# A change to a kernel

A Trainium2 kernel in Tile. Each change is traced through the code before it is run; then its result is given, and at the end why.

## The inputs

From the reference program:

~~~python
kernel_name = 'mk_seq_preln_d2_jaxref_r4_53f6dd'
~~~

The reference program's inputs, by name, type and shape:

~~~text
L0_attn_x: float32 [4, 1024, 256]
L0_attn_ln_w: float32 [256]
L0_attn_ln_b: float32 [256]
L0_attn_Wi: float32 [64, 256]
L0_attn_bi: float32 [64]
L0_attn_Wf: float32 [64, 256]
L0_attn_bf: float32 [64]
L0_attn_Wz: float32 [64, 256]
L0_attn_bz: float32 [64]
L0_attn_Wo: float32 [64, 256]
L0_attn_bo: float32 [64]
L0_attn_Wp: float32 [256, 64]
L0_attn_bp: float32 [256]
L0_ffn_w12: float32 [8, 1024, 256]
L0_ffn_w3: float32 [8, 256, 512]
L0_ffn_gate_w: float32 [8, 256]
L1_attn_Q: float32 [64, 256, 16]
L1_attn_K: float32 [64, 256, 16]
L1_attn_V: float32 [64, 256, 16]
L1_attn_W: float32 [256, 64, 16]
L1_ffn_gate_w: bfloat16 [32, 256]
L1_ffn_bias: float32 [32]
L1_ffn_W1: bfloat16 [32, 256, 128]
L1_ffn_W3: bfloat16 [32, 256, 128]
L1_ffn_W2: bfloat16 [32, 128, 256]
L1_ffn_sw1: bfloat16 [128, 256]
L1_ffn_sw3: bfloat16 [128, 256]
L1_ffn_sw2: bfloat16 [256, 128]
~~~

## The kernel

This version passes the check below. Parts that the changes do not touch are left out, as marked.

~~~python
from contextlib import ExitStack
import concourse.bass as bass
import concourse.tile as tile
from concourse import mybir
from concourse._compat import with_exitstack
from concourse.masks import make_identity
F32 = mybir.dt.float32
BF16 = mybir.dt.bfloat16
I32 = mybir.dt.int32
AF = mybir.ActivationFunctionType
ALU = mybir.AluOpType
AX = mybir.AxisListType
PSUM = bass.MemoryType.PSUM
DRAM = bass.MemoryType.DRAM
P = 128
B, S, D = 4, 1024, 256
NC_ = D // P
NT = S // P
TT = B * NT
EPS = 1e-5
N0 = 64
E0, H0, K0 = 8, 512, 2
QROWS = B * S + P
NQ_A = -(-(B * S - E0 * (P - 1)) // P)
NQ_1 = (B * S + E0 * (P - 1)) // P
NQT = (B * S * K0 + E0 * (P - 1)) // P
NH, DH = 16, 64
E1, I1, K1 = 32, 128, 4
CAP = 2 * (2 * 512) * K1 // E1
# ... lines 30 to 32 left out
LOWEST = -3.0e38
# ... lines 34 to 60 left out
):
    nc = tc.nc
    const = ctx.enter_context(tc.tile_pool(name="const", bufs=1))
# ... lines 64 to 68 left out
    xtp = ctx.enter_context(tc.tile_pool(name="xT", bufs=2))
# ... lines 70 to 72 left out
        for hf in range(2):
# ... lines 74 to 76 left out
    ident = const.tile([P, P], F32, name="ident")
    make_identity(nc, ident)
    eps_t = const.tile([P, 1], F32, name="eps_t")
    nc.gpsimd.memset(eps_t, EPS)
    lower = const.tile([P, P], F32, name="lower0")
# ... lines 82 to 86 left out
    ones = const.tile([P, P], F32, name="ones0")
# ... lines 88 to 90 left out
        nc.scalar.activation(r, var, AF.Sqrt, bias=eps_t)
# ... lines 92 to 94 left out
        mv = pool.tile([P, NT, 2], F32, name=f"mv_{name}", tag="ln_mv")
        for i in range(NT):
            st = pool.tile([P, 6], F32, name=f"st_{name}_{i}", tag="ln_st")
# ... lines 98 to 100 left out
    def normalized_T(pool, ps_pool, ps_tag, b, mv, r, name, evacuate, keep=None, bufs=None):
# ... lines 102 to 108 left out
                xn = pool.tile([P, D], F32, name=f"xn_{name}_{i}", tag="ln_xn", bufs=bufs)
# ... lines 110 to 120 left out
    xTs = {}
    def l3_prepare(b, sm, ps, tag, bufs):
        nm = f"l3_{b}"
        mv, r = ln_stats(sm, b, nm)
        xT = xtp.tile([P, NC_, S], F32, name=f"l3_xT{b}", tag="xT")
        normalized_T(
            sm, ps, tag, b, mv, r, nm,
            lambda c, t0, pt: nc.vector.tensor_copy(xT[:, c, t0 : t0 + 512], pt), bufs=bufs,
        )
        return xT
# ... lines 131 to 136 left out
    with ExitStack() as ph:
        wff = ph.enter_context(tc.tile_pool(name="w_ffn", bufs=1))
        rt = ph.enter_context(tc.tile_pool(name="l2_route", bufs=1))
        mid = ph.enter_context(tc.tile_pool(name="l2_mid", bufs=2))
        sm = ph.enter_context(tc.tile_pool(name="l2_small", bufs=2))
        ps_t = ph.enter_context(tc.tile_pool(name="l2_pst", bufs=2, space=PSUM))
        ps_h = ph.enter_context(tc.tile_pool(name="l2_psh", bufs=1, space=PSUM))
        ps_y = ph.enter_context(tc.tile_pool(name="l2_psy", bufs=1, space=PSUM))
# ... lines 145 to 147 left out
        NU = NT
        HT0 = NT // 2
        HS = S // 2
# ... lines 151 to 185 left out
        slots = rt.tile([P, TT, E0], F32, name="slots0")
# ... lines 187 to 204 left out
                st = sm.tile([P, 6], F32, name=f"st_{name}_{b}_{i}", tag="st", bufs=4)
# ... lines 206 to 219 left out
                    xn = sm.tile([P, D + 2], F32, name=f"xn_{name}_{b}_{i}", tag="xn", bufs=4)[:, :D]
# ... lines 221 to 249 left out
            xT = xtp.tile([P, 2, NC_, HS], F32, name=f"l1_xT{u}", tag="xT")
# ... lines 251 to 319 left out
        def l2_route(u):
# ... lines 321 to 324 left out
            xT = xtp.tile([P, 2, NC_, HS], F32, name=f"l2_xT{u}", tag="xT")
# ... lines 326 to 348 left out
            run = sm.tile([P, NU + 1, E0], F32, name=f"run_{u}", tag="run")
# ... lines 350 to 356 left out
            pp = ps_t.tile([P, NU, E0], F32, name=f"pos_{u}", tag="t")
# ... lines 358 to 390 left out
        def l2_count(pn, op, name):
            n = 2 * NU + 1 if op == ALU.is_le else 4 * NU
            first = 1 if op == ALU.is_le else 0
            more = sm.tile([P, D + 2], F32, name=f"more_{name}", tag="xn", bufs=4)
            more = more[:, : E0 * (n - first)].rearrange("p (e n) -> p e n", e=E0)
# ... lines 396 to 414 left out
        def l2_tiles(cum, shifts, base, skip, n, name):
# ... lines 416 to 428 left out
            step = rt.tile([P, 2, ns * E0], F32, name=f"step_{name}")
# ... lines 430 to 483 left out
        def l2_load(t, src, n):
            xg = mid.tile([P, D + 2], F32, name=f"xg0_{t}", tag="xg", bufs=5)
            row0 = nc.values_load(
                src, engines=[mybir.EngineType.SP], min_val=0, max_val=E0 * QROWS,
# ... lines 488 to 492 left out
            for before in sent[n - LAG : n]:
                wait_for(i, before.name, "rows of the queue")
            return xg
        def l2_rows_T(t, xg, bank):
# ... lines 497 to 499 left out
            pt = bank[:, 0].rearrange("p (c m) -> p c m", c=NC_)
# ... lines 501 to 506 left out
        def l2_hidden(t, xgT, src):
            e = nc.values_load(
                src, engines=[mybir.EngineType.PE], min_val=0, max_val=E0 - 1,
# ... lines 510 to 520 left out
            hid = mid.tile([P, H0], F32, name=f"hid0_{t}", tag="hid")
# ... lines 522 to 524 left out
        def l2_hidden_T(t, hid):
            pt = ps_h.tile([P, H0 // P, P], F32, name=f"phT_{t}", tag="ht")
# ... lines 527 to 531 left out
        def l2_out(t, hidT, e, py):
# ... lines 533 to 537 left out
            ys = mid.tile([P, D], F32, name=f"ys0_{t}", tag="ys", bufs=4)
# ... lines 539 to 543 left out
        def l2_experts(tiles, behind):
# ... lines 545 to 550 left out
            for t in range(n + 2):
# ... lines 552 to 557 left out
                if t == T_LATE:
                    mixer.close()
                    late.append(ph.enter_context(tc.tile_pool(name="l2_psl", bufs=2, space=PSUM)))
                bank = ps_y.tile([P, 2, D], F32, name=f"pxy_{t}", tag="y")
                if t >= 2:
                    py = bank[:, 1]
                    if t >= T_LATE:
                        py = late[0].tile([P, D], F32, name=f"py_{t}", tag="py")
# ... lines 566 to 569 left out
        def l2_take(u, n, back_i, col, rows, behind_inst, pool, tag):
            b, i = tiles_of(u)[n]
            ygs = []
            for k in range(K0):
# ... lines 574 to 580 left out
                if k == 0:
                    wait_for(gather, behind_inst.name, "two gathers a step")
                ygs.append(yg)
            def add():
# ... lines 585 to 629 left out
        half = (NQT - NQ_A) // 2
        listed.append(l2_tiles(cumB, [shB1, shB2], NQ_A, 0, half, "B"))
# ... lines 632 to 644 left out
        tiles = [
# ... lines 646 to 649 left out
        with tc.manual_schedule(engines={mybir.EngineType.PE}):
            l2_experts(tiles, behind)
        later = [
# ... lines 653 to 655 left out
    l4 = ctx.enter_context(tc.tile_pool(name="l4", bufs=1, side="right"))
    l4s = ctx.enter_context(tc.tile_pool(name="l4_small", bufs=1, side="right"))
# ... lines 658 to 661 left out
    sw1_t = l4.tile([P, NC_, I1], F32, name="sw1_t")
    nc.gpsimd.dma_start(out=sw1_t, in_=s_w1)
    sw3_t = l4.tile([P, NC_, I1], F32, name="sw3_t")
    nc.gpsimd.dma_start(out=sw3_t, in_=s_w3)
    sw2_t = l4.tile([P, D], F32, name="sw2_t")
# ... lines 667 to 669 left out
    def l4_iota(name, n, step, base, channel):
        ti = l4s.tile([P, n], I32, name=f"{name}_i", tag=f"iota{n}")
        nc.gpsimd.iota(ti, pattern=[[step, n]], base=base, channel_multiplier=channel)
# ... lines 673 to 679 left out
    for b in range(B):
        nc.vector.tensor_copy(x[b][:, :, XP - 1], tok4[:, b * NT : (b + 1) * NT])
    zeros1 = l4s.tile([P, 512], F32, name="zeros1", tag="shid", bufs=2)[:, :XP]
# ... lines 683 to 690 left out
    class Scatters:
        LAG = 8
        def __init__(self, out, bound):
            self.out, self.bound, self.sent = out, bound, []
        def __call__(self, idx, src):
            i = nc.gpsimd.indirect_dma_start(
                out=self.out, out_offset=bass.IndirectOffsetOnAxis(ap=idx, axis=0),
                in_=src, in_offset=None, bounds_check=self.bound, oob_is_err=False,
            ).ins
            for before in self.sent[-self.LAG + 1 :]:
                tc.declare_no_dep(i, before, reason="different rows")
            if len(self.sent) >= self.LAG:
                wait_for(i, self.sent[-self.LAG].name, "lag")
            self.sent.append(i)
        def wait(self, i):
            for before in self.sent[-self.LAG :]:
                wait_for(i, before.name, "rows")
    to_slots = Scatters(xs_d, NSLOT - 1)
# ... lines 709 to 714 stand in the diff
        half = slice(h * HT, (h + 1) * HT)
        for i in range(h * HT, (h + 1) * HT):
# ... lines 717 to 749 stand in the diff
            selx[:, :, :E1], score, bias1_t.unsqueeze(1).to_broadcast([P, HT, E1])
        )
        top = l4s.tile([P, HT, 8], F32, name=f"top_{nm}", tag="top1")
# ... lines 753 to 758 stand in the diff
        mask = l4s.tile([P, HT, E1], F32, name=f"mask_{nm}", tag="mask1")
        nc.vector.tensor_scalar(mask, rep[:, :, :E1], LOWEST, None, ALU.is_equal)
        run = l4s.tile([P, HT + 1, E1], F32, name=f"run_{nm}", tag="run1", bufs=2)
        if runs1:
            nc.vector.tensor_copy(run[:, 0, :], runs1[-1][:, HT, :])
        else:
            nc.vector.memset(run[:, 0, :], 0.0)
# ... lines 766 to 774 stand in the diff
        nc.vector.scalar_tensor_tensor(free, pp, float(CAP), mask, ALU.is_lt, ALU.mult)
        nc.vector.tensor_mul(slot, slot, free)
        srt = l4s.tile([P, HT, 8], F32, name=f"srt_{nm}", tag="srt1")
        for q in range(HT):
            nc.vector.max(srt[:, q, :], slot[:, q, :])
        srt = srt[:, :, :K1]
        nc.vector.tensor_copy(x[b][:, half, D + 2 : D + 2 + K1], srt)
        none = l4s.tile([P, HT, K1], F32, name=f"none_{nm}", tag="none1")
        nc.vector.tensor_scalar(none, srt, 0.0, float(NSLOT + 1), ALU.is_equal, ALU.mult)
        nc.vector.tensor_add(none, none, srt)
        row = l4s.tile([P, HT, K1], I32, name=f"row_{nm}", tag="row1")
        nc.vector.tensor_scalar(row, none, 1.0, None, ALU.subtract)
# ... lines 787 to 792 stand in the diff
        nc.vector.tensor_scalar_max(gsum, gsum, 1e-12)
        nc.vector.reciprocal(gsum, gsum)
        nc.vector.tensor_mul(score, score, gsum.unsqueeze(2).to_broadcast([P, HT, E1]))
        for k in range(K1):
            eq = l4s.tile([P, HT, E1], F32, name=f"eq_{nm}_{k}", tag="eq1")
            nc.vector.tensor_tensor(
                eq, slot, srt[:, :, k : k + 1].to_broadcast([P, HT, E1]), ALU.is_equal
            )
            nc.vector.tensor_mul(eq, eq, score)
# ... lines 802 to 834 stand in the diff
        nc.vector.tensor_copy(ident_b, ident)
        mask = wat.tile([P, HT * P], F32, name="mask_a")
        nc.gpsimd.memset(mask, 0.0)
        nc.gpsimd.affine_select(
            out=mask[:, 3 * P :], in_=mask[:, 3 * P :], compare_op=ALU.is_ge, fill=-MASKED, base=0,
            pattern=[[-1, P]], channel_multiplier=1,
        )
        NW = NT * 6
        sel_i = sm.tile([NW, NT, 2, 3], I32, name="sel_i", tag="sel_i", bufs=1)
        nc.gpsimd.iota(sel_i, pattern=[[6, NT], [1, 2], [2, 3]], base=0, channel_multiplier=-1)
        sel_z = sm.tile([NW, NT, 2, 3], F32, name="sel_z", tag="sel_z", bufs=1)
        nc.vector.tensor_scalar(sel_z, sel_i, 0.0, None, ALU.is_equal)
        sel_r = sm.tile([NW, NT, 2], F32, name="sel_r", tag="sel_r", bufs=1)
        nc.vector.tensor_reduce(sel_r, sel_z, AX.X, ALU.add)
        sel = wat.tile([NW, NT, 2, DH], BF16, name="sel")
        nc.vector.tensor_copy(sel, sel_r.unsqueeze(3).to_broadcast([NW, NT, 2, DH]))
        wq_t = wat.tile([P, NC_, NH * DH], F32, name="wq_t")
        wk_t = wat.tile([P, NC_, NH * DH], F32, name="wk_t")
        wv_t = wat.tile([P, NC_, NH * DH], F32, name="wv_t")
        for cols in (slice(0, P), slice(P, NH * DH)):
            for w, src in ((wq_t, w_q), (wk_t, w_k), (wv_t, w_v)):
# ... lines 856 to 1047 stand in the diff
        mid = ph.enter_context(tc.tile_pool(name="l4_mid", bufs=2))
        ps_t = ph.enter_context(tc.tile_pool(name="l4_pst", bufs=2, space=PSUM))
        ps_h = ph.enter_context(tc.tile_pool(name="l4_psh", bufs=2, space=PSUM))
        ps_y = ph.enter_context(tc.tile_pool(name="l4_psy", bufs=2, space=PSUM))
        def l4_weights(g):
            es = slice(8 * g, 8 * g + 8)
            tiles = []
            for nm, src, shape in (
                ("w1", e_w1, [P, 8, NC_, I1]), ("w3", e_w3, [P, 8, NC_, I1]), ("w2", e_w2, [P, 8, D])
            ):
                w = wmo.tile(shape, F32, name=f"{nm}_g{g}", tag=f"{nm}_g")
                nc.gpsimd.dma_start(out=w, in_=src[:, es])
                tiles.append(w)
            return tiles
        ew = {g: l4_weights(g) for g in range(3)}
        xs_view = xs_d.rearrange("(e c p) w -> e p c w", c=CAP // P, p=P)
        def l4_load(e):
            xg = mid.tile([P, 2, XP], F32, name=f"xg_{e}", tag="xg", bufs=4)
            to_slots.wait(nc.sync.dma_start(out=xg, in_=xs_view[e]).ins)
            return xg
        def l4_rows_T(e, xg):
            for s in range(2):
                nc.vector.tensor_scalar(
                    xg[:, s, :D], xg[:, s, :D], xg[:, s, D : D + 1], xg[:, s, D + 1 : D + 2],
                    ALU.subtract, ALU.mult,
                )
            eq = mid.tile([P, 2, K1], F32, name=f"heq_{e}", tag="heq")
# ... lines 1075 to 1079 left out
            to = mid.tile([P, 2], F32, name=f"to_{e}", tag="to")
            nc.vector.tensor_reduce(to, eq, AX.X, ALU.add)
            to_i = mid.tile([P, 2], I32, name=f"to_i_{e}", tag="to_i", bufs=4)
            nc.vector.scalar_tensor_tensor(to_i, to, float(FAR), xg[:, :, XP - 1], ALU.add, ALU.add)
            pt = ps_t.tile([P, NC_, CAP], F32, name=f"ptg_{e}", tag="t")
            for c in range(NC_):
                for s in range(2):
                    nc.tensor.transpose(
                        pt[:, c, s * P : (s + 1) * P], xg[:, s, c * P : (c + 1) * P], ident
                    )
            xgT = mid.tile([P, NC_, CAP], F32, name=f"xgT_{e}", tag="xgT")
            nc.scalar.copy(xgT, pt)
            return xgT, to_i
        def l4_hidden(e, xgT):
            w1g, w3g, _ = ew[e // 8]
            p1 = ps_h.tile([P, CAP], F32, name=f"e1_{e}", tag="h1")
            p3 = ps_h.tile([P, CAP], F32, name=f"e3_{e}", tag="h3")
            for w, pq in ((w1g, p1), (w3g, p3)):
# ... lines 1098 to 1101 left out
            hid = mid.tile([P, CAP], F32, name=f"eh_{e}", tag="ehid")
            nc.scalar.activation(hid, p1, AF.Silu)
            nc.vector.tensor_mul(hid, hid, p3)
            return hid
        def l4_out(e, hid, to_i):
            py = ps_y.tile([P, 2, D], F32, name=f"ey_{e}", tag="y")
            for s in range(2):
                nc.tensor.matmul(
                    py[:, s, :], hid[:, s * P : (s + 1) * P], ew[e // 8][2][:, e % 8, :],
                    start=True, stop=True,
                )
            ys = mid.tile([P, 2, D], F32, name=f"ys_{e}", tag="ys", bufs=4)
            nc.scalar.copy(ys, py)
            for s in range(2):
                to_tokens(to_i[:, s : s + 1], ys[:, s, :])
        AHEAD = 3
        xgs = {e: l4_load(e) for e in range(AHEAD)}
        rows = {0: l4_rows_T(0, xgs.pop(0))}
        hids = {}
        for e in range(E1 + 1):
            if e + AHEAD < E1:
                xgs[e + AHEAD] = l4_load(e + AHEAD)
            if e < E1:
                xgT, to_i = rows.pop(e)
                hids[e] = l4_hidden(e, xgT), to_i
            if e + 1 < E1:
                rows[e + 1] = l4_rows_T(e + 1, xgs.pop(e + 1))
            if e >= 1:
                l4_out(e - 1, *hids.pop(e - 1))
# ... lines 1131 to 1137 stand in the diff
            to_tokens.wait(
                nc.sync.dma_start(out=yg, in_=yt_rows[t]).ins
            )
            for k in range(K1):
                nc.vector.scalar_tensor_tensor(
                    x[b][:, i, :D], yg[:, k, :], gates1[:, t, k : k + 1], x[b][:, i, :D],
                    ALU.mult, ALU.add,
                )
            nc.scalar.dma_start(out=out_view[b][:, i, :], in_=x[b][:, i, :D])
def _layout(inputs):
    import numpy as np
# ... lines 1149 to 1152 left out
    arrays = {
# ... lines 1154 to 1162 left out
        "w_q": chunks(g["L1_attn_Q"].transpose(1, 2, 0).reshape(D, NH * DH)),
        "w_k": chunks(g["L1_attn_K"].transpose(1, 2, 0).reshape(D, NH * DH)),
        "w_v": chunks(g["L1_attn_V"].transpose(1, 2, 0).reshape(D, NH * DH)),
# ... lines 1166 to 1190 left out
~~~

## The check

Each version is built for the chip and then run in the instruction-level simulator with its race detector on. The run must end, and the outputs must be finite and agree with the reference within bounds. A version can fail by a data race, a semaphore race, a deadlock, NaN or inf, wrong values, a read of memory that it has not written, or a refusal by the build. The simulator fills memory that was never written with NaN and refuses most reads of bytes that still belong to an earlier tile. Tile gives a tile its slot at its first write; tiles of one tag take their slots in the order in which the code first writes them, while other ready work may be reordered; a deadlock over slots is found when the kernel is built. The race detector takes semaphore waits and drains, with what follows from them, as order. Queue order serves between TensorE's matmuls and transposes, except in the row-tile case below; on another engine it does not order a compute instruction's write after an earlier compute instruction's read, whatever the distance. It also counts as data races, when nothing orders them, two engines on one PSUM bank and 32-partition quadrant, reads included; two matmuls from different row tiles of one tiling mode into one bank and quadrant; and two Pool instructions in which different Q7 cores both read or both write the same 16 partitions, the cores being counted from each operand's start partition. A wait on an engine's compute instruction covers its earlier compute instructions. Most reads of SBUF or PSUM bytes last written under another tensor's name are refused, padding included.

## Change 1, to the kernel above

~~~diff
--- before.py
+++ after.py
@@ -709,6 +709,19 @@
     to_tokens = Scatters(yt_d, B * S * K1 - 1)
     runs1 = []
     hid1 = {}
+    def rstd_pieces(var, name):
+        v = l4s.tile([P, NT], F32, name=f"v_{name}", tag="rs_v")[:, : var.shape[-1]]
+        nc.vector.tensor_scalar(v, var, EPS, None, ALU.add)
+        nc.vector.tensor_scalar(var, v, -0.5, None, ALU.pow)
+        t = l4s.tile([P, NT], F32, name=f"t_{name}", tag="rs_t")[:, : var.shape[-1]]
+        nc.vector.tensor_mul(t, var, var)
+        nc.vector.tensor_mul(t, t, v)
+        nc.vector.tensor_scalar(t, t, -0.5, 1.5, ALU.mult, ALU.add)
+        nc.vector.tensor_mul(var, var, t)
+    def mm2(out, lhsT, rhs, start, stop):
+        for par in range(2):
+            r = slice(par * DH, (par + 1) * DH)
+            nc.tensor.matmul(out[r], lhsT[:, r], rhs, start=start, stop=stop)
     def l4_route(b, h, sm, ps, tag):
         nm = f"l4_{b}_{h}"
         HT = NT // 2
@@ -717,33 +730,40 @@
             st = l4s.tile([P, 6], F32, name=f"st_{nm}_{i}", tag="st1")
             nc.vector.bn_stats(st, x[b][:, i, :D])
             nc.vector.bn_aggr(x[b][:, i, D : D + 2], st)
-        r = l4s.tile([P, HT], F32, name=f"r_{nm}", tag="r1")
-        nc.scalar.activation(r, x[b][:, half, D + 1], AF.Sqrt, bias=eps_t)
-        nc.vector.reciprocal(x[b][:, half, D + 1], r)
-        pts = [ps.tile([P, 512], F32, name=f"pt_{nm}_{c}", tag=tag) for c in range(NC_)]
+            if i % 2:
+                yield "dve"
+        rstd_pieces(x[b][:, half, D + 1], nm)
+        xns = []
         for i in range(h * HT, (h + 1) * HT):
             xn = sm.tile([P, D], F32, name=f"xn_{nm}_{i}", tag="ln_xn", bufs=4)
             nc.vector.tensor_scalar(
                 xn, x[b][:, i, :D], x[b][:, i, D : D + 1], x[b][:, i, D + 1 : D + 2],
                 ALU.subtract, ALU.mult,
             )
-            for c in range(NC_):
-                q = i % HT
-                nc.tensor.transpose(
-                    pts[c][:, q * P : (q + 1) * P], xn[:, c * P : (c + 1) * P], ident
-                )
+            xns.append(xn)
         xT = l4s.tile([P, NC_, 512], F32, name=f"xT_{nm}", tag="xT1")
         for c in range(NC_):
-            nc.scalar.copy(xT[:, c, :], pts[c])
+            yield "pe"
+            pt = ps.tile([P, 512], F32, name=f"pt_{nm}_{c}", tag=tag)
+            for q in range(HT):
+                nc.tensor.transpose(
+                    pt[:, q * P : (q + 1) * P], xns[q][:, c * P : (c + 1) * P], ident
+                )
+            yield "post"
+            nc.scalar.copy(xT[:, c, :], pt)
+        yield "pe"
         pl = ps.tile([P, HT, E1], F32, name=f"pl_{nm}", tag=tag)
         for q in range(HT):
             for c in range(NC_):
-                nc.tensor.matmul(
+                mm2(
                     pl[:, q, :], xT[:, c, q * P : (q + 1) * P], gate1_t[:, c, :],
-                    start=(c == 0), stop=(c == NC_ - 1),
-                )
+                    c == 0, c == NC_ - 1,
+                )
+        yield "post"
         score = l4s.tile([P, HT, E1], F32, name=f"score_{nm}", tag="score")
-        nc.scalar.activation(score, pl, AF.Sigmoid)
+        nc.scalar.activation(score, pl, AF.Exp, scale=-1.0)
+        nc.vector.tensor_scalar(score, score, 1.0, None, ALU.add)
+        nc.vector.reciprocal(score, score)
         selx = l4s.tile([P, HT, E1 + 8], F32, name=f"selx_{nm}", tag="selx")
         nc.vector.memset(selx[:, :, E1:], LOWEST)
         nc.vector.tensor_add(
@@ -753,6 +773,7 @@
         for q in range(HT):
             nc.vector.max(top[:, q, :], selx[:, q, :E1])
         nc.vector.memset(top[:, :, K1:], LOWEST)
+        yield "dve"
         rep = l4s.tile([P, HT, E1 + 8], F32, name=f"rep_{nm}", tag="rep1")
         for q in range(HT):
             nc.vector.match_replace(rep[:, q, :], top[:, q, :], selx[:, q, :], LOWEST)
@@ -766,9 +787,13 @@
         runs1.append(run)
         for q in range(HT):
             nc.vector.tensor_add(run[:, q + 1, :], run[:, q, :], mask[:, q, :])
+        yield "pe"
         pp = ps.tile([P, HT, E1], F32, name=f"pos_{nm}", tag=tag)
-        nc.tensor.matmul(pp, lower, mask, start=True, stop=False)
-        nc.tensor.matmul(pp, ones, run[:, :HT, :], start=False, stop=True)
+        for par in range(2):
+            r = slice(par * DH, (par + 1) * DH)
+            nc.tensor.matmul(pp[r], lower[:, r], mask, start=True, stop=False)
+            nc.tensor.matmul(pp[r], ones[:, r], run[:, :HT, :], start=False, stop=True)
+        yield "post"
         slot = l4s.tile([P, HT, E1], F32, name=f"slot_{nm}", tag="slot1")
         nc.vector.tensor_add(slot, pp, slot1.unsqueeze(1).to_broadcast([P, HT, E1]))
         free = l4s.tile([P, HT, E1], F32, name=f"free_{nm}", tag="free1")
@@ -787,6 +812,20 @@
         for q in range(HT):
             for k in range(K1):
                 to_slots(row[:, q, k : k + 1], x[b][:, h * HT + q, :XP])
+        hid = l4s.tile([P, 512], F32, name=f"sh_{nm}", tag="shid", bufs=2)
+        for w in (sw1_t, sw3_t):
+            yield "pe"
+            pt = ps.tile([P, 512], F32, name=f"s{0 if w is sw1_t else 1}_{nm}", tag=tag)
+            for c in range(NC_):
+                mm2(pt, w[:, c, :], xT[:, c, :], c == 0, c == NC_ - 1)
+            yield "post"
+            if w is sw1_t:
+                nc.scalar.activation(hid, pt, AF.Exp, scale=-1.0)
+                nc.vector.tensor_scalar(hid, hid, 1.0, None, ALU.add)
+                nc.vector.reciprocal(hid, hid)
+            nc.vector.tensor_mul(hid, hid, pt)
+        hid1[b, h] = hid
+        yield "dve"
         gsum = l4s.tile([P, HT], F32, name=f"gsum_{nm}", tag="gsum1")
         nc.vector.tensor_mul(score, score, mask)
         nc.vector.tensor_reduce(gsum, score, AX.X, ALU.add)
@@ -802,33 +841,57 @@
             nc.vector.tensor_reduce(
                 gates1[:, b * NT + h * HT : b * NT + (h + 1) * HT, k], eq, AX.X, ALU.add
             )
-        p1 = ps.tile([P, 512], F32, name=f"s1_{nm}", tag=tag)
-        p3 = ps.tile([P, 512], F32, name=f"s3_{nm}", tag=tag)
-        for w, pt in ((sw1_t, p1), (sw3_t, p3)):
-            for c in range(NC_):
-                nc.tensor.matmul(pt, w[:, c, :], xT[:, c, :], start=(c == 0), stop=(c == NC_ - 1))
-        hid = l4s.tile([P, 512], F32, name=f"sh_{nm}", tag="shid", bufs=2)
-        nc.scalar.activation(hid, p1, AF.Silu)
-        nc.vector.tensor_mul(hid, hid, p3)
-        hid1[b, h] = hid
     def l4_shared(b, h, ps, tag):
         hid = hid1.pop((b, h))
         for th in range(2):
+            yield "pe"
             py = ps.tile([P, 2, D], F32, name=f"sy_{b}_{h}_{th}", tag=tag)
             for tq in range(2):
                 t = 2 * th + tq
-                nc.tensor.matmul(
-                    py[:, tq, :], hid[:, t * P : (t + 1) * P], sw2_t, start=True, stop=True
-                )
+                mm2(py[:, tq, :], hid[:, t * P : (t + 1) * P], sw2_t, True, True)
+            yield "post"
             i = h * (NT // 2) + 2 * th
             nc.vector.tensor_add(x[b][:, i : i + 2, :D], py, x[b][:, i : i + 2, :D])
+    def l3_prepare_pieces(b, sm, ps, tag):
+        nm = f"l3_{b}"
+        mv = sm.tile([P, NT, 2], F32, name=f"mv_{nm}", tag="ln_mv", bufs=1)
+        for i in range(NT):
+            st = sm.tile([P, 6], F32, name=f"st_{nm}_{i}", tag="ln_st", bufs=1)
+            nc.vector.bn_stats(st, x[b][:, i, :D])
+            nc.vector.bn_aggr(mv[:, i, :], st)
+            if i % 2:
+                yield "dve"
+        rstd_pieces(mv[:, :, 1], nm)
+        xT = xtp.tile([P, NC_, S], F32, name=f"l3_xT{b}", tag="xT")
+        for g in range(NT // 4):
+            xns = []
+            for i in range(4 * g, 4 * g + 4):
+                xn = sm.tile([P, D], F32, name=f"xn_{nm}_{i}", tag="ln_xn", bufs=4)
+                nc.vector.tensor_scalar(
+                    xn, x[b][:, i, :D], mv[:, i, 0:1], mv[:, i, 1:2], ALU.subtract, ALU.mult
+                )
+                xns.append(xn)
+            for c in range(NC_):
+                yield "pe"
+                pt = ps.tile([P, 512], F32, name=f"pt_{nm}_{g}_{c}", tag=tag)
+                for q in range(4):
+                    nc.tensor.transpose(
+                        pt[:, q * P : (q + 1) * P], xns[q][:, c * P : (c + 1) * P], ident
+                    )
+                yield "post"
+                nc.vector.tensor_copy(xT[:, c, g * 512 : (g + 1) * 512], pt)
+        xTs[b] = xT
+    def drain(pieces):
+        for _ in pieces:
+            pass
     with ExitStack() as ph:
         wat = ph.enter_context(tc.tile_pool(name="w_att", bufs=1))
         sm = ph.enter_context(tc.tile_pool(name="l3_small", bufs=3))
         mid = ph.enter_context(tc.tile_pool(name="l3_mid", bufs=2))
         ps_s = ph.enter_context(tc.tile_pool(name="l3_pss", bufs=4, space=PSUM))
         ps_t = ph.enter_context(tc.tile_pool(name="l3_pst", bufs=2, space=PSUM))
-        ps_a = ph.enter_context(tc.tile_pool(name="l3_psa", bufs=2, space=PSUM))
+        ps_a = ph.enter_context(tc.tile_pool(name="l3_psa", bufs=1, space=PSUM))
+        ps_p = ph.enter_context(tc.tile_pool(name="l3_psp", bufs=1, space=PSUM))
         NP = NH // 2
         HT = NT // 2
         ident_b = wat.tile([P, P], BF16, name="ident_b")
@@ -856,192 +919,319 @@
                 nc.sync.dma_start(out=w[:, :, cols], in_=src[:, :, cols])
         wo_t = wat.tile([P, NP, D], F32, name="wo_t")
         nc.scalar.dma_start(out=wo_t, in_=w_o)
-        def l3_project(b, pair, xT, nm, w, scale):
-            t = mid.tile([P, S], F32, name=f"{nm}_{b}_{pair}", tag=nm)
-            for hf in range(2):
-                cols = slice(hf * 512, hf * 512 + 512)
-                pp = ps_s.tile([P, 512], F32, name=f"p{nm}_{b}_{pair}_{hf}", tag="s")
+        qs, ks, vs, ls, ys = {}, {}, {}, {}, {}
+        GROUPS = [(0, 1), (2, 3), (4,), (5,), (6,), (7,)]
+        NG = len(GROUPS)
+        units = [(b, p, g) for b in range(B) for p in range(NP) for g in range(NG)]
+        NU3 = len(units)
+        def parts(u):
+            tiles = GROUPS[units[u][2]]
+            return [(i, 0) for i in tiles] if len(tiles) == 2 else [(tiles[0], kc) for kc in range(2)]
+        def width(i, kc):
+            return min((i + 1) * P - kc * 512, 512)
+        def queries(b, p, hf, keys):
+            nm, w, to, scale = ("k", wk_t, ks, 1.0) if keys else ("q", wq_t, qs, -1.0 / 256.0)
+            cols = slice(hf * 512, hf * 512 + 512)
+            held = {}
+            def pe():
+                held[0] = pp = ps_p.tile([P, 512], F32, name=f"p{nm}_{b}_{p}_{hf}", tag="p")
                 for c in range(NC_):
-                    nc.tensor.matmul(
-                        pp, w[:, c, pair * P : (pair + 1) * P], xT[:, c, cols],
-                        start=(c == 0), stop=(c == NC_ - 1),
+                    mm2(
+                        pp, w[:, c, p * P : (p + 1) * P], xTs[b][:, c, cols], c == 0, c == NC_ - 1
                     )
-                nc.scalar.mul(t[:, cols], pp, scale)
-            return t
-        def l3_project_v(b, pair, xT):
-            v = mid.tile([P, NT, P], F32, name=f"v_{b}_{pair}", tag="v")
-            for hf in range(2):
-                pv = ps_s.tile([P, HT, P], F32, name=f"pv_{b}_{pair}_{hf}", tag="s")
+            def post():
+                if hf == 0:
+                    to[b, p] = mid.tile([P, S], F32, name=f"{nm}_{b}_{p}", tag=nm)
+                nc.scalar.mul(to[b, p][:, cols], held[0], scale)
+            return pe, post
+        def values(b, p, hf):
+            held = {}
+            def pe():
+                held[0] = pv = ps_p.tile([P, HT, P], F32, name=f"pv_{b}_{p}_{hf}", tag="p")
                 for q in range(HT):
                     i = hf * HT + q
                     for c in range(NC_):
-                        nc.tensor.matmul(
-                            pv[:, q, :], xT[:, c, i * P : (i + 1) * P],
-                            wv_t[:, c, pair * P : (pair + 1) * P],
-                            start=(c == 0), stop=(c == NC_ - 1),
+                        mm2(
+                            pv[:, q, :], xTs[b][:, c, i * P : (i + 1) * P],
+                            wv_t[:, c, p * P : (p + 1) * P], c == 0, c == NC_ - 1,
                         )
-                nc.vector.tensor_copy(v[:, hf * HT : (hf + 1) * HT, :], pv)
-            return v
-        def l3_scores(nm, tiles, q, k, l):
-            ps = {}
-            for i in tiles:
-                for kc in range(i // HT + 1):
-                    n = min((i + 1) * P - kc * 512, 512)
-                    for par in range(2):
-                        rows = slice(par * DH, (par + 1) * DH)
-                        t = ps_s.tile([P, 512], F32, name=f"ps_{nm}_{i}_{kc}_{par}", tag="s")
-                        nc.tensor.matmul(
-                            t[:, :n], q[rows, i * P : (i + 1) * P],
-                            k[rows, kc * 512 : kc * 512 + n], start=True, stop=True,
-                        )
-                        ps[i, kc, par] = t
-            pes = {}
-            for i in tiles:
-                kd = i // HT
-                n = (i + 1) * P - kd * 512
-                for par in range(2):
-                    m = sm.tile([P, 2], F32, name=f"nm_{nm}_{i}_{par}", tag="nm", bufs=8)
-                    for kc in range(kd):
-                        nc.vector.tensor_reduce(m[:, kc : kc + 1], ps[i, kc, par], AX.X, ALU.min)
-                    t = ps[i, kd, par]
-                    nc.vector.tensor_tensor_reduce(
-                        out=t[:, :n], in0=t[:, :n], in1=mask[:, 512 - n :], scale=1.0,
-                        scalar=-LOWEST if kd == 0 else m[:, 0:1], op0=ALU.add, op1=ALU.min,
-                        accum_out=m[:, 1:2],
-                    )
-                    for kc in range(kd + 1):
-                        w = n if kc == kd else 512
-                        pe = sm.tile(
-                            [P, 512], F32, name=f"pe_{nm}_{i}_{kc}_{par}", tag="pe", bufs=8
-                        )
-                        inst = nc.scalar.activation(
-                            pe[:, :w], ps[i, kc, par][:, :w], AF.Exp, bias=m[:, 1:2], scale=-1.0,
-                            accum_out=l[:, i, kc, par : par + 1],
-                        )
-                        pes[i, kc, par] = pe
-            paced.append(inst.ins)
-            return pes
-        flip = [0]
-        def l3_transpose(nm, tiles, pes):
-            nb = tiles[-1] + 1
-            pTs = []
-            for par in range(2):
-                pT = sm.tile([P, nb, len(tiles) * P], F32, name=f"pT_{nm}_{par}", tag=f"pT{par}")
-                for a, i in enumerate(tiles):
-                    for kc in range(i // HT + 1):
-                        n = min(i + 1 - kc * HT, HT)
-                        pt = ps_t.tile([P, HT, P], F32, name=f"pt_{nm}_{i}_{kc}_{par}", tag="t")
-                        pe = pes[i, kc, par]
-                        for j in range(n):
-                            nc.tensor.transpose(pt[:, j, :], pe[:, j * P : (j + 1) * P], ident)
-                        flip[0] = (flip[0] + 1) % 5
-                        to = pT[:, kc * HT : kc * HT + n, a * P : (a + 1) * P]
-                        if flip[0] % 2:
-                            nc.scalar.copy(to, pt[:, :n, :])
-                        else:
-                            nc.vector.tensor_copy(to, pt[:, :n, :])
-                pTs.append(pT)
-            return pTs
-        def l3_values(tiles, pTs, v, pa):
-            i0, nb = tiles[0], tiles[-1] + 1
-            for j in range(nb):
-                a = max(j - i0, 0)
-                cols = slice((i0 + a) % HT * P, ((tiles[-1]) % HT + 1) * P)
-                for par in range(2):
-                    rows = slice(par * DH, (par + 1) * DH)
-                    nc.tensor.matmul(
-                        pa[rows, cols], v[:, j, rows], pTs[par][:, j, a * P :],
-                        start=(j == 0), stop=(j == nb - 1),
-                    )
-        def l3_norm(nm, l, ys):
+            def post():
+                if hf == 0:
+                    vs[b, p] = mid.tile([P, NT, P], F32, name=f"v_{b}_{p}", tag="v")
+                nc.vector.tensor_copy(vs[b, p][:, hf * HT : (hf + 1) * HT, :], held[0])
+            return pe, post
+        wbs, wTs = {}, {}
+        def norm_parts(b, p):
+            l = ls.pop((b, p))
+            nm = f"{b}_{p}"
             nc.vector.tensor_add(l[:, HT:, 0, :], l[:, HT:, 0, :], l[:, HT:, 1, :])
-            w = sm.tile([P, NT, 2], F32, name=f"rl_{nm}", tag="rl", bufs=2)
+            w = sm.tile([P, NT, 2], F32, name=f"rl_{nm}", tag="rl", bufs=1)
             nc.vector.reciprocal(w, l[:, :, 0, :])
-            wb = sm.tile([P, NT, 3, 2], BF16, name=f"wb_{nm}", tag="wb", bufs=2)
+            wbs[0] = wb = sm.tile([P, NT, 3, 2], BF16, name=f"wb_{nm}", tag="wb", bufs=1)
             for part in range(3):
                 nc.vector.tensor_copy(wb[:, :, part, :], w)
                 if part < 2:
                     nc.vector.tensor_sub(w, w, wb[:, :, part, :])
-            pw = ps_t.tile([NW, P], BF16, name=f"pw_{nm}", tag="t")
-            nc.tensor.transpose(pw, wb.rearrange("p i a b -> p (i a b)"), ident_b)
-            wT = sm.tile([NW, P], BF16, name=f"wT_{nm}", tag="wT", bufs=2)
-            nc.vector.tensor_copy(wT, pw)
-            for hf in range(2):
-                pb = ps_t.tile([P, HT, P], F32, name=f"pb_{nm}_{hf}", tag="t")
+        def norm_T(b, p):
+            held = {}
+            def pe():
+                held[0] = pw = ps_p.tile([NW, P], BF16, name=f"pw_{b}_{p}", tag="p")
+                nc.tensor.transpose(pw, wbs[0].rearrange("p i a b -> p (i a b)"), ident_b)
+            def post():
+                wTs[0] = wT = sm.tile([NW, P], BF16, name=f"wT_{b}_{p}", tag="wT", bufs=1)
+                nc.vector.tensor_copy(wT, held[0])
+            return pe, post
+        def norm(b, p, hf):
+            held = {}
+            def pe():
+                held[0] = pb = ps_p.tile([P, HT, P], F32, name=f"pb_{b}_{p}_{hf}", tag="p")
                 for q in range(HT):
                     nc.tensor.matmul(
-                        pb[:, q, :], sel[:, hf * HT + q].rearrange("k a m -> k (a m)"), wT,
+                        pb[:, q, :], sel[:, hf * HT + q].rearrange("k a m -> k (a m)"), wTs[0],
                         start=True, stop=True,
                     )
-                y = ys[hf]
-                nc.vector.tensor_mul(y, y, pb.rearrange("p q m -> p (q m)"))
-        def l3_out(b, y):
+            def post():
+                y = ys[b, p][:, hf * 512 : (hf + 1) * 512]
+                nc.vector.tensor_mul(y, y, held[0].rearrange("p q m -> p (q m)"))
+            return pe, post
+        def l3_out(b, ps, tag):
+            y = [ys.pop((b, p)) for p in range(NP)]
             for i in range(NT):
-                po = ps_s.tile([P, D], F32, name=f"pz_{b}_{i}", tag="s")
-                for pair in range(NP):
-                    nc.tensor.matmul(
-                        po, y[pair][:, i * P : (i + 1) * P], wo_t[:, pair, :],
-                        start=(pair == 0), stop=(pair == NP - 1),
-                    )
+                yield "pe"
+                po = ps.tile([P, D], F32, name=f"pz_{b}_{i}", tag=tag)
+                for p in range(NP):
+                    mm2(po, y[p][:, i * P : (i + 1) * P], wo_t[:, p, :], p == 0, p == NP - 1)
+                yield "post"
                 nc.vector.scalar_tensor_tensor(
                     x[b][:, i, :D], po, 0.0625, x[b][:, i, :D], ALU.mult, ALU.add
                 )
-        paced = []
-        GROUPS = [(0, 1), (2, 3), (4,), (5,), (6,), (7,)]
-        units = [(b, p, g) for b in range(B) for p in range(NP) for g in range(len(GROUPS))]
-        qs, ks, vs, ls, ys, pas, pes, pTs = {}, {}, {}, {}, {}, {}, {}, {}
-        def project(b, p, what):
-            if what == 0:
-                qs[b, p] = l3_project(b, p, xTs[b], "q", wq_t, -1.0 / 256.0)
-            elif what == 1:
-                ks[b, p] = l3_project(b, p, xTs[b], "k", wk_t, 1.0)
+        sps, ms, pes, pts, pTs, pas = {}, {}, {}, {}, {}, {}
+        def scores(u, k):
+            b, p, g = units[u]
+            i, kc = parts(u)[k]
+            n = width(i, kc)
+            for par in range(2):
+                rows = slice(par * DH, (par + 1) * DH)
+                t = ps_s.tile([P, 512], F32, name=f"ps_{b}_{p}_{i}_{kc}_{par}", tag="s")
+                nc.tensor.matmul(
+                    t[:, :n], qs[b, p][rows, i * P : (i + 1) * P],
+                    ks[b, p][rows, kc * 512 : kc * 512 + n], start=True, stop=True,
+                )
+                sps[u, k, par] = t
+        def minimum(u, k, par):
+            b, p, g = units[u]
+            i, kc = parts(u)[k]
+            n = width(i, kc)
+            t = sps[u, k, par]
+            if (u, i, par) not in ms:
+                ms[u, i, par] = sm.tile([P, 2], F32, name=f"nm_{b}_{p}_{i}_{par}", tag="nm", bufs=8)
+            m = ms[u, i, par]
+            if kc < i // HT:
+                nc.vector.tensor_reduce(m[:, 0:1], t, AX.X, ALU.min)
             else:
-                vs[b, p] = l3_project_v(b, p, xTs[b])
-        for what in range(3):
-            project(0, 0, what)
-        n = len(units)
-        added = []
-        for u in range(n + 2):
-            if 1 <= u <= len(later):
-                added.append(later[u - 1](paced[-1], sm))
-            if 3 <= u < len(later) + 3:
-                added.pop(0)()
-            if u < n:
-                b, p, g = units[u]
-                if b > 0 and p == 0 and g in (2, 4):
-                    l4_route(b - 1, g // 2 - 1, sm, ps_t, "t")
-                if b > 0 and p == 4 and g in (0, 2):
-                    l4_shared(b - 1, g // 2, ps_s, "s")
+                nc.vector.tensor_tensor_reduce(
+                    out=t[:, :n], in0=t[:, :n], in1=mask[:, 512 - n :], scale=1.0,
+                    scalar=-LOWEST if kc == 0 else m[:, 0:1], op0=ALU.add, op1=ALU.min,
+                    accum_out=m[:, 1:2],
+                )
+        def exps(u, k, par):
+            b, p, g = units[u]
+            i, kc = parts(u)[k]
+            n = width(i, kc)
+            pes[u, k, par] = pe = sm.tile(
+                [P, 512], F32, name=f"pe_{b}_{p}_{i}_{kc}_{par}", tag="pe", bufs=8
+            )
+            inst = nc.scalar.activation(
+                pe[:, :n], sps.pop((u, k, par))[:, :n], AF.Exp, bias=ms[u, i, par][:, 1:2],
+                scale=-1.0, accum_out=ls[b, p][:, i, kc, par : par + 1],
+            )
+            if kc == i // HT:
+                ms.pop((u, i, par))
+            return inst.ins
+        def transposes(u, k):
+            b, p, g = units[u]
+            i, kc = parts(u)[k]
+            pts[u] = [
+                ps_t.tile([P, HT, 2, DH], F32, name=f"pt_{b}_{p}_{i}_{kc}_{r}", tag="t")
+                for r in range(2)
+            ]
+            for j in range(width(i, kc) // P):
+                for par in range(2):
+                    for r in range(2):
+                        rows = slice(r * DH, (r + 1) * DH)
+                        nc.tensor.transpose(
+                            pts[u][r][:, j, par, :],
+                            pes[u, k, par][rows, j * P : (j + 1) * P], ident[rows, rows],
+                        )
+            for par in range(2):
+                pes.pop((u, k, par))
+        def transposed_out(u, k):
+            b, p, g = units[u]
+            tiles = GROUPS[g]
+            i, kc = parts(u)[k]
+            n = width(i, kc) // P
+            if k == 0:
+                pTs[u] = sm.tile(
+                    [P, tiles[-1] + 1, 2, len(tiles) * P], F32, name=f"pT_{b}_{p}_{g}", tag="pT",
+                    bufs=2,
+                )
+            a = i - tiles[0]
+            for r in range(2):
+                to = pTs[u][:, kc * HT : kc * HT + n, :, a * P + r * DH : a * P + (r + 1) * DH]
+                copy = nc.vector.tensor_copy if r else nc.scalar.copy
+                copy(to, pts[u][r][:, :n])
+            pts.pop(u)
+        def weighted(u, blocks):
+            b, p, g = units[u]
+            tiles = GROUPS[g]
+            i0, nb = tiles[0], tiles[-1] + 1
+            hf = i0 // HT
+            if blocks[0] == 0 and i0 % HT == 0:
+                pas[0] = ps_a.tile([P, 512], F32, name=f"pa_{b}_{p}_{hf}", tag="a")
+            for j in blocks:
+                a = max(j - i0, 0)
+                cols = slice((i0 + a) % HT * P, (tiles[-1] % HT + 1) * P)
+                for par in range(2):
+                    rows = slice(par * DH, (par + 1) * DH)
+                    nc.tensor.matmul(
+                        pas[0][rows, cols], vs[b, p][:, j, rows], pTs[u][:, j, par, a * P :],
+                        start=(j == 0), stop=(j == nb - 1),
+                    )
+        def weighted_out(u):
+            b, p, g = units[u]
+            tiles = GROUPS[g]
+            hf = tiles[0] // HT
+            pTs.pop(u)
+            if tiles[-1] % HT == HT - 1:
+                if hf == 0:
+                    ys[b, p] = mid.tile([P, S], F32, name=f"y_{b}_{p}", tag="y", bufs=NP + 2)
+                nc.scalar.copy(ys[b, p][:, hf * 512 : (hf + 1) * 512], pas[0])
+        class Beside:
+            def __init__(self):
+                self.jobs, self.job, self.next = [], None, None
+            def step(self):
+                if self.job is None:
+                    if not self.jobs:
+                        return
+                    self.job = self.jobs.pop(0)
+                try:
+                    self.next = next(self.job)
+                except StopIteration:
+                    self.job = self.next = None
+            def piece(self):
+                if self.next != "pe":
+                    return None
+                return self.step, self.step
+            def tick(self):
+                if self.next != "pe":
+                    self.step()
+        beside = Beside()
+        for what in range(2):
+            for hf in range(2):
+                for f in queries(0, 0, hf, what == 1):
+                    f()
+        for hf in range(2):
+            for f in values(0, 0, hf):
+                f()
+        def run_steps():
+            added, pending = [], []
+            inst = None
+            for s in range(NU3 + 2):
+                su = s if s < NU3 else None
+                tu = s - 1 if 1 <= s <= NU3 else None
+                vu = s - 2 if s >= 2 else None
+                pair, g = divmod(s, NG)
+                b, p = divmod(pair, NP)
+                here, before = (b, p), divmod(pair - 1, NP)
+                ahead = divmod(pair + 1, NP)
+                if g == 2 and p == 0 and 0 < b < B:
+                    beside.jobs.append(l3_out(b - 1, ps_p, "p"))
+                    beside.jobs.append(l4_route(b - 1, 0, sm, ps_p, "p"))
+                if (g, p) == ((2, 0) if b else (0, 4)) and b + 1 < B:
+                    beside.jobs.append(l3_prepare_pieces(b + 1, sm, ps_p, "p"))
+                if g == 2 and p == 0 and 0 < b < B:
+                    beside.jobs.append(l4_route(b - 1, 1, sm, ps_p, "p"))
+                    beside.jobs += [l4_shared(b - 1, h, ps_p, "p") for h in range(2)]
+                side = []
+                more = ahead[0] < B
                 if g == 0:
-                    ls[b, p] = sm.tile([P, NT, 2, 2], F32, name=f"l_{b}_{p}", tag="l")
-                pes[u] = l3_scores(f"{b}_{p}", GROUPS[g], qs[b, p], ks[b, p], ls[b, p])
-                if p == NP - 2 and g == 0 and b + 1 < B:
-                    xTs[b + 1] = l3_prepare(b + 1, sm, ps_t, "t", 4)
-                nb, np_ = divmod(b * NP + p + 1, NP)
-                if 2 <= g <= 4 and nb < B:
-                    project(nb, np_, g - 2)
-            if 1 <= u <= n:
-                b, p, g = units[u - 1]
-                pTs[u - 1] = l3_transpose(f"{b}_{p}_{g}", GROUPS[g], pes.pop(u - 1))
-            if u >= 2:
-                b, p, g = units[u - 2]
-                tiles = GROUPS[g]
-                hf = tiles[0] // HT
-                if tiles[0] % HT == 0:
-                    pas[hf] = ps_a.tile([P, 512], F32, name=f"pa_{b}_{p}_{hf}", tag="a")
-                l3_values(tiles, pTs.pop(u - 2), vs[b, p], pas[hf])
-                if tiles[-1] % HT == HT - 1:
-                    if hf == 0:
-                        ys[b, p] = mid.tile([P, S], F32, name=f"y_{b}_{p}", tag="y", bufs=NP)
-                    nc.scalar.copy(ys[b, p][:, hf * 512 : (hf + 1) * 512], pas[hf])
-                if g == len(GROUPS) - 1:
-                    y = ys[b, p]
-                    l3_norm(f"{b}_{p}", ls[b, p], [y[:, :512], y[:, 512:]])
-                    if p == NP - 1:
-                        l3_out(b, [ys[b, pp] for pp in range(NP)])
-                        if b == B - 1:
-                            for h in range(2):
-                                l4_route(b, h, sm, ps_t, "t")
+                    side = ["beside", "beside", norm_T(*before) if pair else None]
+                elif g == 1:
+                    side = [norm(*before, hf) for hf in range(2)] if pair else []
+                elif g == 2:
+                    side = [queries(*ahead, 0, False) if more else None, "beside"]
+                elif g == 3:
+                    side = [queries(*ahead, 1, False), queries(*ahead, 0, True)] if more else []
+                elif g == 4:
+                    side = [queries(*ahead, 1, True), values(*ahead, 0)] if more else []
+                else:
+                    side = [values(*ahead, 1) if more else None, "beside"]
+                side += [None] * (3 - len(side))
+                def matmuls(k):
+                    piece = side[k]
+                    if piece == "beside":
+                        piece = beside.piece()
+                    if piece is not None:
+                        piece[0]()
+                        pending.append(piece[1])
+                def readers():
+                    while pending:
+                        pending.pop(0)()
+                if tu is not None:
+                    transposes(tu, 0)
+                readers()
+                if tu is not None:
+                    transposed_out(tu, 0)
+                if su is not None:
+                    if g == 0:
+                        ls[here] = sm.tile([P, NT, 2, 2], F32, name=f"l_{b}_{p}", tag="l")
+                    scores(su, 0)
+                if tu is not None:
+                    transposes(tu, 1)
+                if su is not None:
+                    scores(su, 1)
+                    minimum(su, 0, 0)
+                    minimum(su, 1, 0)
+                if tu is not None:
+                    transposed_out(tu, 1)
+                if su is not None:
+                    exps(su, 0, 0)
+                    exps(su, 1, 0)
+                    minimum(su, 0, 1)
+                    minimum(su, 1, 1)
+                matmuls(0)
+                nb = GROUPS[units[vu][2]][-1] + 1 if vu is not None else 0
+                cut = nb // 2 if side[2] is not None else nb
+                if cut:
+                    weighted(vu, range(cut))
+                readers()
+                if su is not None:
+                    exps(su, 0, 1)
+                    inst = exps(su, 1, 1)
+                if g == 0 and pair:
+                    norm_parts(*before)
+                matmuls(1)
+                if nb > cut:
+                    weighted(vu, range(cut, nb))
+                if side[2] is not None:
+                    readers()
+                    matmuls(2)
+                if vu is not None:
+                    weighted_out(vu)
+                beside.tick()
+                if 3 <= s < len(later) + 3:
+                    added.pop(0)()
+                if 1 <= s <= len(later):
+                    added.append(later[s - 1](inst, sm))
+            while pending:
+                pending.pop(0)()
+        with tc.manual_schedule(engines={mybir.EngineType.PE}):
+            run_steps()
+        while beside.jobs or beside.job is not None:
+            beside.step()
+        drain(l3_out(B - 1, ps_s, "s"))
+        for h in range(2):
+            drain(l4_route(B - 1, h, sm, ps_t, "t"))
     taken.close()
     with ExitStack() as ph:
         wmo = ph.enter_context(tc.tile_pool(name="w_moe", bufs=3))
@@ -1131,7 +1321,7 @@
             if e % 8 == 7 and e // 8 + 3 < E1 // 8:
                 ew[e // 8 + 3] = l4_weights(e // 8 + 3)
         for h in range(2):
-            l4_shared(B - 1, h, ps_y, "y")
+            drain(l4_shared(B - 1, h, ps_y, "y"))
         for t in range(TT):
             b, i = divmod(t, NT)
             yg = mid.tile([P, K1, D], F32, name=f"yg_{t}", tag="yg", bufs=4)
~~~

### Trace

1. Hunks in order.
- `rstd_pieces`: new tiles `rs_v`, `rs_t` [P,8]; VectorE add, `ALU.pow`, one Newton step, in place on `var`. `mm2`: one matmul split into two 64-partition output halves.
- `l4_route`: becomes a generator; Sqrt replaced; PSUM tiles of `tag` taken one at a time; sigmoid from Exp, add, reciprocal.
- `pp` position matmuls split by halves.
- Shared expert moved before `gsum`; SiLU from Exp; `hid` tag `shid`, bufs 2.
- `l4_shared` generator; new `l3_prepare_pieces`; `ps_a` goes to 1 buffer, new `ps_p` with 1 buffer.
- Attention rewritten: pe/post pieces through tag `p`, transposes by 64-row tiles into two `t` tiles, `pT` bufs 2, `y` bufs NP+2, `Beside`, `manual_schedule` on PE.
- Final `drain(l4_shared(...))`.

2. `ALU.pow` on VectorE. The line is `nc.vector.tensor_scalar(var, v, -0.5, None, ALU.pow)`. No printed line of the passing kernel uses `pow`; the removed code took the reciprocal root by `AF.Sqrt` on ScalarE and `nc.vector.reciprocal`. The Trainium skill, "Trainium Architecture — The Big Picture", gives VectorE elementwise add, multiply, copy, cast and compare, and names transcendentals such as exp and sqrt as what it is not for; that work goes to ScalarE's tables. A power of −0.5 is such a function. Each version is compiled for the chip before it is simulated, so an ALU op that the engine's `tensor_scalar` cannot encode stops the version there. The call is traced unconditionally: first from `l3_prepare_pieces(1, ...)`, queued at b=0, p=4, g=0 (s=24), and from every `l4_route`. The skill does not list the ALU ops one by one, so this is a strong suspicion of refusal, not a proof. The arithmetic itself is right: y·(1.5 − 0.5·v·y²).

3. PSUM banks. `ps_s` 4, `ps_t` 2, `ps_a` 1, `ps_p` 1: 8 banks. `pt` [P,4,2,64] fp32 is 2048 bytes, one bank. The total equals the earlier 4+2+2.

4. SBUF growth. Old `pT0`, `pT1`: largest tile max(4·256, 8·128)·4 = 4096 bytes, 3 buffers each, 24 KiB. New `pT`: 8·2·128·4 = 8192 bytes, 2 buffers, 16 KiB. `y` grows from 8 to 10 tiles of 4 KiB, +8 KiB. Net near zero; the other pools are left out, so no total is formed.

5. Row tiles and banks. `transposes` writes rows 0:64 into `pts[u][0]` and rows 64:128 into `pts[u][1]`, two live tiles, so different row tiles meet different banks. `ident[rows, rows]` starts at partition 0 or 64 like its input. `scores` uses one `s` tile per `par`, four per unit, four slots. When a `t` or `s` slot is reused, the new writer waits for the release, which follows the copies or exps of the older tile. `mm2` outputs are column tiles with K=128 on disjoint quadrants, which the Trainium skill, "PSUM — Partial Sum Buffer", treats as independent in one bank. No collision is left.

6. Accumulation flags. In `pl`, for q=0: c=0 starts halves 0 and 1, c=1 adds; q=1 starts only after that group is done. The start clears bits, not data, so q=0's sums stay. In `weighted`, group (0,1): j=0 writes columns 0:256 with start, j=1 adds on 128:256. Group (2,3) starts on 256:512 afterwards. With `cut`, only at g=0 and pair>0: vu is group (6,), nb=7, cut=3; blocks 0..2, then a side piece into the `p` bank, then 3..6 with no start. The `a` bank sees no other writer between, so the sums hold.

7. One `a` slot. For pair 0: vu=0 at s=2 allocates, vu=1 at s=3 is copied out, vu=2 at s=4 allocates, vu=5 at s=7 is copied out, s=8 allocates. Every copy is traced before the next allocation.

8. One `p` slot under fixed PE order. `matmuls(0)` follows a `readers()`, `matmuls(1)` follows the second, `matmuls(2)` the third; the last post runs at the next step's first `readers()`. A pending beside post could be disturbed by `tick`: while it is pending `next` is "post", and `tick` then steps the job. At g=2, `matmuls(1)` runs the pe step, `tick` runs the post and stops at the next yield; the pending step then runs at the next `readers()`. If that yield was "pe", this runs the next pe piece early and leaves `next` at "post". At g=3 `matmuls(0)` then allocates `p` for `queries` while the beside tile is unread; its post comes at the `tick` of that step. The beside reader needs only its own matmuls, which stand earlier on PE, and the other engines are freely scheduled, so the slot is released without a cycle. Order of first writes stays the code order. The hazard looks closed, though it leans on the scheduler.

9. Norm timing. For pair−1, the last exps run at s=6·pair−1, `norm_parts` at g=0 before `matmuls(2)` = `norm_T`, whose post runs at the first `readers()` of g=1, before `norm` reads `wTs[0]`. `norm(…,1)`'s post runs at g=2's first `readers()`, after `weighted_out` at g=1 wrote `y[:, 512:]`. For the last pair, s=192 has pair=32, g=0, before=(3,7); s=193 runs both norms; the trailing `while pending` finishes. `l3_out(b−1)` is queued at g=2, after that.

10. `xTs[b+1]` in time? It is first read at p=7, g=2. For b=0 the job has 4 "dve" steps, 4 pe/post pairs, queued at s=24, needed at s=44: twenty ticks and several slots suffice. For b=1 it stands behind `l3_out` (17 steps) and `l4_route` (about 16), with 13 of its own; 42 outer steps with ticks plus four beside slots per six steps give well over 46. No missing key. `y` slots: 10 hold eight of batch b−1 plus pairs 0 and 1; the eleventh is allocated at pair 2, s≈15 into the batch, when `l3_out` has had 13 outer steps and is about done.

11. `shid` slots. `hid` of (b−1,0) and (b−1,1) fill both; `l4_shared` frees them before the next batch's route is stepped, as jobs run in order.

12. Values. Exp(−x) overflows only for x below about −88; on normalised inputs this is not expected. `hid` = sigmoid·p1, then ·p3, which equals the removed SiLU product. `rstd_pieces(mv[:, :, 1])` leaves the factor where `mv[:, i, 1:2]` reads it. Width n·128 is written in `pe` and only that is transposed.

13. Weighing. Banks, flags, slots and indices close on the printed lines; step 8 is a lesser, schedule-dependent risk of deadlock. The `pow` of step 2 is traced on every schedule and is met at the build, before any simulation. The forecast is that the build refuses the `ALU.pow` instruction on VectorE.

Verdict before the run: the build refuses it (chance of passing: 33 in 100).

### Result

The version deadlocked.

~~~text
DeadlockException: Deadlock detected!
Tile selx_l4_1_1_18212 (needed by I-18213, InstMemset from kernel.py::768) is waiting for a slot of tag 'selx' of pool 'l4_small' (bufs=1); all of that tag's slots are held by selx_l4_1_0_16233.
Tile y_2_2_14930 (needed by I-14931, InstTensorCopy from kernel.py::1108) is waiting for a slot of tag 'y' of pool 'l3_mid' (bufs=10); all of that tag's slots are held by y_1_0_9315, y_1_1_9878, y_1_2_10442, y_1_3_10975, y_1_4_11618, y_1_5_12163, y_1_6_12688, y_1_7_13252, y_2_0_13851, y_2_1_14366.
Tile xn_l3_3_0_17054 (needed by I-17055, InstTensorScalarPtr from kernel.py::870) is waiting for a slot of tag 'ln_xn' of pool 'l3_small' (bufs=4); all of that tag's slots are held by xn_l4_1_0_0_15790, xn_l4_1_0_1_15792, xn_l4_1_0_2_15794, xn_l4_1_0_3_15796.
Tile pa_2_2_1_14991 (needed by I-14992, InstMatmult from kernel.py::1096) is waiting for a slot of tag 'a' of pool 'l3_psa' (bufs=1); all of that tag's slots are held by pa_2_2_0_14814.
If the tiles on a line above must be live at the same time, raise bufs= for their tag or give some of them another tag.
  line 1377, in kernel: with tile.TileContext(nc) as tc:
~~~

## Trying a fix

`y_2_2` waits while `y_1_0` to `y_1_7`, `y_2_0` and `y_2_1` hold all 10 slots of `y`. `pa_2_2_1` waits on `pa_2_2_0`, whose copy writes `y_2_2`; the `selx` and `ln_xn` lines follow. Only `l3_out(1)` frees `y_1_*`, by eight matmul pieces. `tick` never starts a "pe" piece, so a pair gives about four. Batch 1 queues 28, and `l4_route(0, 1)` and both `l4_shared` run into batch 2. Counted out, `l3_out(1)` starts at p=1, g=4 and has four pieces traced at p=2, g=3, where `y_2_2` is written. Fixed PE order puts the other four behind `pa_2_2_1`. The fault is `side += [None] * (3 - len(side))`. One repair is to give more places; running `l3_out` next would still fail in batch 3. `tick` must also leave a pending "post" alone.

~~~diff
--- before.py
+++ after.py
@@ -1124,5 +1124,5 @@
                 return self.step, self.step
             def tick(self):
-                if self.next != "pe":
+                if self.next not in ("pe", "post"):
                     self.step()
         beside = Beside()
@@ -1167,5 +1167,5 @@
                 else:
                     side = [values(*ahead, 1) if more else None, "beside"]
-                side += [None] * (3 - len(side))
+                side += ["beside" if g >= 2 else None] * (3 - len(side))
                 def matmuls(k):
                     piece = side[k]
~~~

A pair now offers eight places: two each at g=0, 2 and 5, one each at 3 and 4. A batch's 28 pieces and about 18 ticks fit in 48 steps, so `l3_out` starts at once and ends before `y` of pair 2. g=1 stays without one, since `norm` must follow `weighted_out`. No tile or byte is added. Each post is now traced before the next `p` tile. A fault hidden behind the deadlock, a race or a wrong value, remains the main risk. Chance of passing: 77 in 100.

The patched version was refused by the build.

~~~text
DOES NOT COMPILE: (TensorScalarPtr: I-7395)Source Kernel "kernel:"File "kernel.py",line 715 [INTERNAL_ERROR] [NCC_IXCG864] ISA check failed
 6# 0x0000562CC1E9059B in bin/walrus_driver
[cut]
~~~

### A second try, on top of the first

The first try's fault is gone: no deadlock over slots is reported, and another fault that it hid now shows, in code generation. The message is cut, but what is printed names `TensorScalarPtr`, I-7395, line 715, and an ISA check that failed. Counted from 709, line 715 is `nc.vector.tensor_scalar(var, v, -0.5, None, ALU.pow)` in `rstd_pieces`, a line of the change; step 2 of the trace suspected it. The line above, an add of the same form, is not named, so the op on VectorE is what is refused. A repair has to supply a reciprocal root without it. Exp(-0.5 ln v) does so; the Trainium skill, "ScalarE: Activation LUTs", places exp and ln in one set. Both callers share the helper, and no other printed line uses `ALU.pow`.

~~~diff
--- before.py
+++ after.py
@@ -713,5 +713,6 @@
         v = l4s.tile([P, NT], F32, name=f"v_{name}", tag="rs_v")[:, : var.shape[-1]]
         nc.vector.tensor_scalar(v, var, EPS, None, ALU.add)
-        nc.vector.tensor_scalar(var, v, -0.5, None, ALU.pow)
+        nc.scalar.activation(var, v, AF.Ln)
+        nc.scalar.activation(var, var, AF.Exp, scale=-0.5)
         t = l4s.tile([P, NT], F32, name=f"t_{name}", tag="rs_t")[:, : var.shape[-1]]
         nc.vector.tensor_mul(t, var, var)
~~~

Both functions are ScalarE activations, `v` is a variance plus `EPS` and so positive, and the Newton step squares the relative error of the table values. No tile is added, and Tile orders the ScalarE writes with the VectorE reads. New risks are the build's handling of `AF.Ln` and routing ties moved by rounding. The simulator has not yet run this version, so races or wrong values in the rewritten attention may still be hidden; that weighs most. Chance of passing: 77 in 100.

The patched version passed the check.

The run confirms both patches together: the slots close, the build accepts `AF.Ln`, and the check passes. It does not prove the `tick` edit alone, nor the patched version on a chip, where it was not run. For the check the patch cures both faults. It gives up the root on VectorE. The first try's reason for leaving g=1 without a place holds for a third place at the end of `side`, where the patch adds its places: the `readers()` in front of it would trace the second `norm` post before `weighted_out`. It does not exclude a place between the two `norm` pieces, which would keep that order.

## Why change 1 failed

The rule for the deadlock comes from the message and the code: a slot is free only after its last reader, and `manual_schedule` fixes where that reader stands on PE. The earlier kernel called `l3_out` right after the last pair of a batch, so no backlog could delay it.

The second rule comes from the refused build: a slot check passed is not an encoding passed. Code generation tests each instruction only once the slots close. `AF.Sqrt` and `nc.vector.reciprocal` had kept `ALU.pow` out.

On a chip. The build stops while the instructions are being ordered, so no program exists and nothing reaches a chip.

The trace in hindsight. Step 10 went wrong: "when `l3_out` has had 13 outer steps and is about done". It assumed that the job starts when it is queued and advances at every step. `jobs.pop(0)` is reached only after the active job ends, and it takes the previous batch's jobs first. The same step's "well over 46" is loose, since a tick does not advance a job that stands at "pe": the three jobs take 17+17+13 = 47 steps, and `xTs[2]` is set eight outer steps before its use. Its conclusion that no key is missing holds.

Step 7 checked that each `a` copy is traced before the next allocation, but not that the copy needs a `y` slot. Step 8 saw `tick` take the pending post and missed that this voids both g=0 slots whenever the pending step runs a `pe` piece early, as it does all through `l3_out`. The patched version removes that.

Step 2 holds: its suspicion of `ALU.pow` was borne out once the slots closed. Step 13 ranked that fault first, yet the deadlock is found earlier, while the kernel is built. It was also false in saying that the slots close on the printed lines: the `y` and `a` slots do not.

To carry over. When a change feeds deferred jobs from a queue into a fixed engine order, run the queue by hand over a later batch with the backlog of the one before. Compare the step of a tag's last reader with the step at which that tag needs one slot more than `bufs`. A fault found early in the build says nothing of a suspect instruction that is encoded later.
